# Packing the edge-sort one-hot to the number of groups a batch can fill, with the spare payload rows zeroed once

A Trainium2 kernel in raw Bass, reviewed for correctness before it was run.

## The reference

~~~python
import numpy as np
import jax
import jax.numpy as jnp
def _softmax(x, axis=-1):
    return jax.nn.softmax(x, axis=axis)
def _gelu(x):
    return jax.nn.gelu(x, approximate=True)
def _silu(x):
    return jax.nn.silu(x)
def _sigmoid(x):
    return jax.nn.sigmoid(x)
def _layernorm(x, axis=-1, eps=1e-05):
    m = jnp.mean(x, axis=axis, keepdims=True)
    v = jnp.var(x, axis=axis, keepdims=True)
    return (x - m) / jnp.sqrt(v + eps)
def _scatter_add(tgt, idx, src, axis=0):
    return tgt.at[idx].add(src)
def _segment_sum(src, seg, n):
    return jax.ops.segment_sum(src, seg, n)
kernel_name = 'mk_gnn_resnorm_d1_gnn_r8_c74cbb'
def setup_inputs(seed: int=0):
    np.random.seed(seed)
    _w = jnp.asarray
    def _rec_inputs():
        import jax
        import jax.numpy as jnp
        _gk = jax.random.key(seed)
        x = -0.0003713 + 1 * jax.random.normal(jax.random.fold_in(_gk, 1), (6250, 256), jnp.float32)
        src = jax.random.randint(jax.random.fold_in(_gk, 2), (100000,), 0, 6250, jnp.int32)
        dst = jnp.minimum((6250 * jax.random.uniform(jax.random.fold_in(_gk, 3), (100000,)) ** 2.0).astype(jnp.int32), 49999)
        _o = jnp.argsort(dst, stable=True)
        src = src[_o]
        dst = dst[_o]
        edge_attr_64 = 0.000189758 + 1.00013 * jax.random.normal(jax.random.fold_in(_gk, 12), (100000, 64), jnp.float32)
        return (x, src, dst, edge_attr_64)
    x, src, dst, edge_attr_64 = _rec_inputs()
    def _L0_gnn_setup():
        import jax, jax.numpy as jnp
        import numpy as np
        N_NODES = 6250
        N_EDGES = 100000
        NODE_IN = 256
        EDGE_OUT = 64
        GLOBAL_IN = 128
        NODE_OUT = 256
        HIDDEN = 512
        N_GRAPHS = 64
        key = jax.random.key(seed)
        ks = jax.random.split(key, 8)
        x = jax.random.normal(ks[0], (N_NODES, NODE_IN), dtype=jnp.float32)
        edge_index = jax.random.randint(ks[1], (2, N_EDGES), 0, N_NODES, dtype=jnp.int64)
        edge_attr = jax.random.normal(ks[2], (N_EDGES, EDGE_OUT), dtype=jnp.float32)
        u = jax.random.normal(ks[3], (N_GRAPHS, GLOBAL_IN), dtype=jnp.float32)
        batch = jnp.sort(jax.random.randint(ks[4], (N_NODES,), 0, N_GRAPHS, dtype=jnp.int64))
        in_dim = NODE_IN + EDGE_OUT + GLOBAL_IN
        b1s = 1.0 / np.sqrt(in_dim)
        b2s = 1.0 / np.sqrt(HIDDEN)
        W1 = jax.random.uniform(ks[5], (in_dim, HIDDEN), dtype=jnp.float32, minval=-b1s, maxval=b1s)
        b1 = jnp.zeros((HIDDEN,), dtype=jnp.float32)
        W2 = jax.random.uniform(ks[6], (HIDDEN, NODE_OUT), dtype=jnp.float32, minval=-b2s, maxval=b2s)
        b2 = jnp.zeros((NODE_OUT,), dtype=jnp.float32)
        return {'x': x, 'edge_index': edge_index, 'edge_attr': edge_attr, 'u': u, 'batch': batch, 'W1': W1, 'b1': b1, 'W2': W2, 'b2': b2}
    _L0_gnn_all = _L0_gnn_setup()
    _L0_gnn_in = {k: v for k, v in _L0_gnn_all.items() if k in ('u', 'W1', 'b1', 'W2', 'b2')}
    del _L0_gnn_all
    return {'x': x, 'src': src, 'dst': dst, 'edge_attr_64': edge_attr_64, 'L0_gnn_u': _L0_gnn_in['u'], 'L0_gnn_W1': _L0_gnn_in['W1'], 'L0_gnn_b1': _L0_gnn_in['b1'], 'L0_gnn_W2': _L0_gnn_in['W2'], 'L0_gnn_b2': _L0_gnn_in['b2']}
def reference(x, src, dst, edge_attr_64, L0_gnn_u, L0_gnn_W1, L0_gnn_b1, L0_gnn_W2, L0_gnn_b2):
    import jax
    import jax.numpy as jnp
    def _L0_gnn_ref(x, edge_index, edge_attr, u, batch, W1, b1, W2, b2):
        import jax, jax.numpy as jnp
        import numpy as np
        N_NODES = 6250
        N_EDGES = 100000
        NODE_IN = 256
        EDGE_OUT = 64
        GLOBAL_IN = 128
        NODE_OUT = 256
        HIDDEN = 512
        N_GRAPHS = 64
        n = x.shape[0]
        src = edge_index[0]
        sums = jax.ops.segment_sum(edge_attr, src, num_segments=n)
        counts = jax.ops.segment_sum(jnp.ones((edge_attr.shape[0],), edge_attr.dtype), src, num_segments=n)
        edge_attr_agg = sums / jnp.maximum(counts, 1.0)[:, None]
        u_expanded = u[batch]
        combined = jnp.concatenate([x, edge_attr_agg, u_expanded], axis=1)
        h = jax.nn.relu(combined @ W1 + b1)
        return h @ W2 + b2
    edge_index = jnp.stack([src, dst])
    batch0 = jnp.zeros((6250,), jnp.int32)
    x = _layernorm(x + _L0_gnn_ref(x, edge_index, edge_attr_64, L0_gnn_u, batch0, L0_gnn_W1, L0_gnn_b1, L0_gnn_W2, L0_gnn_b2), axis=-1)
    return x
_drawn_inputs = setup_inputs
def setup_inputs(seed=0):
    import zlib
    import numpy as np
    out = dict(_drawn_inputs(seed))
    spreads = {'L0_gnn_b1': (0.0, 0.1), 'L0_gnn_b2': (0.0, 0.1)}
    factors = {}
    for name, (base, spread) in spreads.items():
        noise = np.random.default_rng([zlib.crc32(name.encode()), seed]).standard_normal(out[name].shape)
        drawn = base * np.exp(spread * noise) if base else spread * noise
        out[name] = jnp.asarray(drawn.astype(out[name].dtype))
    for name, factor in factors.items():
        out[name] = (out[name] * factor).astype(out[name].dtype)
    return out
~~~

## The kernel before

This version passed the check below.

Parts that the change does not touch are left out, as marked.

~~~python
from contextlib import ExitStack
import concourse.bass as bass
from concourse import mybir
F32 = mybir.dt.float32
F32R = mybir.dt.float32r
BF16 = mybir.dt.bfloat16
I16 = mybir.dt.int16
I32 = mybir.dt.int32
U32 = mybir.dt.uint32
U16 = mybir.dt.uint16
U8 = mybir.dt.uint8
ALU = mybir.AluOpType
ACT = mybir.ActivationFunctionType
AX = mybir.AxisListType
P = 128
NODES, DIM = 6250, 256
EDGES, FEAT = 100000, 64
HID = 512
EPS = 1e-5
NP = 125
COLS = NODES // NP
BUCKETS = COLS // 2
ROW = FEAT + 1
XPART = 112
KX = DIM // P
KH = HID // P
FULL = EDGES // P
PART_ROWS = EDGES - FULL * P
BT = 3
CB = 6
CT = BT * CB
PITCH = [FEAT + 2 * h for h in range(3)]
PLANE_AT = CT * PITCH[1]
EDGE_COLS = 2 * PLANE_AT + CT * PITCH[2]
CHUNKS = -(-(FULL + 1) // CT)
TILES = CHUNKS * CT
BATCHES = CHUNKS * CB
HALF_S = CB // 2
HALF_C = CHUNKS // 2
GROUP = 4
SLOTS = GROUP
assert (BT * P + BUCKETS * (GROUP - 1)) // GROUP <= P
MOST_GROUPS = (BT * P + BUCKETS * (GROUP - 1)) // GROUP
PLANE = FEAT + 2
PART = 3 * PLANE
NODE = PLANE + FEAT
GROW = SLOTS * PART
LAST_EDGES = [sum(P if t < FULL - (CHUNKS - 1) * CT else PART_ROWS if t == FULL - (CHUNKS - 1) * CT else 0
                  for t in range(s, CT, CB)) for s in range(CB)]
MOST_ROWS = (CHUNKS - 1) * CB * MOST_GROUPS + sum((n + BUCKETS * (GROUP - 1)) // GROUP for n in LAST_EDGES)
SUPERS = (MOST_ROWS + BUCKETS * (P - 1)) // P
SUPER_PAIRS = -(-SUPERS // 2)
ZERO_SUPER = 2 * SUPER_PAIRS
TRASH = (ZERO_SUPER + 2) * P
TRASH_SLOTS = CB
ZTRASH = TRASH + TRASH_SLOTS * P
CLEARS = BUCKETS + 1
SORT_ROWS = ZTRASH + CLEARS * P
SPARE = P - MOST_GROUPS
SUPER_COLS = -(-SUPERS // P)
PLACES = SLOTS * P
OWN = 1024
assert MOST_GROUPS * GROUP < OWN
E1 = BUCKETS + 1
SOON = 24
MAGIC = 12582912.0
CLEAR_BATCHES = BATCHES - SOON
CLEAR_LAST = CLEARS * P - (SPARE - 1) * CLEAR_BATCHES
assert 0 < CLEAR_LAST <= CLEAR_BATCHES
FAR = 1.0e6
FAR_ROW = 65000.0
BIN = BUCKETS * CT
TILE_BIN = BUCKETS * CB
BANK_COLS = 512 // ROW
PAIR_BANKS = -(-BUCKETS // BANK_COLS)
BANKS = 2 * PAIR_BANKS
PSUM_BUFS = 3
PAIR_BUFS = 8
HOT_BUFS = 4
BODY = 2 * PAIR_BUFS
UNUSED = 512 - (BUCKETS - (PAIR_BANKS - 1) * BANK_COLS) * ROW
FILLERS = 17
SUP_TURNS = SUPER_PAIRS // PAIR_BUFS
PLACES_AT_ONCE = 4
assert 2 * SUPER_PAIRS - SUP_TURNS * BODY <= PLACES_AT_ONCE
ACT_SLOT = SLOTS - 1
ACT_OF = 4
ACT_TURN = BODY // ACT_OF * (ACT_OF - 1)
def act_slots(k):
    return k // ACT_OF * (ACT_OF - 1) + min(k % ACT_OF, ACT_OF - 1)
TURN = 3
TURNS = CHUNKS // TURN
assert CHUNKS == TURNS * TURN + 2
X_FIRST = 3
WHERE_CHUNK = 30
X_LAST = COLS - CHUNKS - X_FIRST
LOOK = 11
LOOKS = -(-(BATCHES - SOON) // LOOK)
assert LOOKS + 3 <= CHUNKS and LOOK <= SOON and X_FIRST % TURN == 0
X_COLS = 10
X_PIECES = COLS // X_COLS
X_PIECE = X_COLS * DIM
B2_AHEAD = 3
Z_BUFS = 3
assert X_PIECES * X_COLS == COLS and X_COLS % 2 == 0 and X_COLS // 2 >= B2_AHEAD
STEPS = COLS // 2
PAIR = 10
PAIRS = STEPS // PAIR
NW = 2 * NP
def build(nc, x, src, attr, u, w1, b1, w2, b2, out):
    sorted_rows = nc.dram_tensor("sorted_rows", [SORT_ROWS, GROW], BF16, kind="Internal").ap()
    first_d = nc.dram_tensor("first_d", [BATCHES, E1], U8, kind="Internal").ap()
    jump_d = nc.dram_tensor("jump_d", [BATCHES, E1], U16, kind="Internal").ap()
    clear_d = nc.dram_tensor("clear_d", [CLEARS * P], U32, kind="Internal").ap()
    where_d = nc.dram_tensor("where_d", [2, SUPER_COLS * P], I32, kind="Internal").ap()
# ... lines 116 to 121 left out
    with ctx:
        def sb(name, shape, dt=F32):
            return ctx.enter_context(nc.sbuf_tensor(name, shape, dt))
        def edge_sb(name, shape, dt=F32):
            return edge_ctx.enter_context(nc.sbuf_tensor(name, shape, dt))
        def pb(name, shape, dt=F32):
            return ctx.enter_context(nc.psum_tensor(name, shape, dt))
        def sem(name):
            return ctx.enter_context(nc.semaphore(name))
# ... lines 131 to 152 left out
        tri = edge_sb("tri", [P, P], BF16)
        tri_strict = edge_sb("tri_strict", [P, P], BF16)
        ones = edge_sb("ones", [P, P], BF16)
        group_size = edge_sb("group_size", [P, P], BF16)
        place_of = edge_sb("place_of", [P, PLACES], I16)
        pos = edge_sb("pos", [P, TILES])
        picked = edge_sb("picked", [P, SOON])
        node_at = edge_sb("node_at", [P, TILES])
        idx = edge_sb("idx", [P, BATCHES], U32)
        zidx = edge_sb("zidx", [P, CLEARS], U32)
        zero_rows = edge_sb("zero_rows", [P, GROW], BF16)
        attr_buf = [edge_sb(f"attr_buf{a}", [P, EDGE_COLS]) for a in range(TURN)]
        perm_all = edge_sb("perm", [P, CB * BT * PLACES // 2])
        perm = [perm_all[:, s * BT * PLACES // 2:(s + 1) * BT * PLACES // 2].bitcast(BF16).rearrange(
            "p (t w) -> p t w", w=PLACES) for s in range(CB)]
        payload_all = edge_sb("payload", [P, CB * GROW // 2])
        payload = [payload_all[:, s * GROW // 2:(s + 1) * GROW // 2].bitcast(BF16) for s in range(CB)]
        lane_i = edge_sb("lane_i", [P, 1], I32)
        lane = edge_sb("lane", [P, 2])
        trash_i = edge_sb("trash_i", [P, BATCHES], I32)
        trash = edge_sb("trash", [P, BATCHES])
        ztrash_i = edge_sb("ztrash_i", [P, CLEARS], I32)
        ztrash = edge_sb("ztrash", [P, CLEARS])
        super_i = edge_sb("super_i", [P, SUPER_COLS], I32)
        super_f = edge_sb("super_f", [P, SUPER_COLS])
        one_chunk = edge_sb("one_chunk", [P, 2 * CHUNKS - 1], BF16)
        groups_b = edge_sb("groups_b", [P, CB, BUCKETS], BF16)
# ... lines 180 to 199 left out
            return bass.AP(halves.tensor, 2 * t * FEAT + 1,
                           [list(halves.ap[0]), [2 * (PLANE_AT + 2 * t), 3], [2, PLANE]])
        H_AT = (COLS * KH * NP * 4 - CHUNKS * BIN * 2) // 4
        in_bucket = pre[:, H_AT:COLS * KH * NP].bitcast(BF16)
        def scratch(at, n):
            return perm_all[:, at * TILES:at * TILES + n]
        src_i = scratch(0, TILES).bitcast(I32)
        src_f = scratch(1, TILES)
        work = scratch(2, TILES)
        node_p = scratch(3, TILES)
        node_c = scratch(4, TILES)
        bucket = payload_all[:, 0:TILES // 2].bitcast(BF16)
        assert 5 * TILES <= CB * BT * PLACES // 2 and TILES <= CB * GROW
        EARLY = X_FIRST * KH * NP
        def early(at, n):
            return pre[:, EARLY + at:EARLY + at + n]
        w1u = early(0, HID)
        x_first = early(HID, X_FIRST * DIM)
        first = pre[:, H_AT - BATCHES * E1 // 4:H_AT].bitcast(U8)
        jumps_at = H_AT - BATCHES * E1 // 4 - BATCHES * E1 // 2
        jumps = pre[:, jumps_at:jumps_at + BATCHES * E1 // 2].bitcast(U16)
        assert all((c + X_FIRST + 1) * KH * NP <= jumps_at + (SOON + (c - 1) * LOOK) * E1 // 2 for c in range(1, LOOKS + 1))
        assert (LOOKS + X_FIRST + 1) * KH * NP <= H_AT - BATCHES * E1 // 4
        made_at = EARLY + HID + X_FIRST * DIM
        def making(at, n):
# ... lines 225 to 228 left out
        row_of = making(TILE_BIN + 3 * CB * E1, CB * (1 + E1)).rearrange("p (s b) -> p s b", s=CB)
        assert made_at + TILE_BIN + 3 * CB * E1 + CB * (1 + E1) <= jumps_at
        assert MOST_GROUPS < 256 and SORT_ROWS < FAR_ROW < 65536
        xs = sb("xs", [P, COLS * DIM])
        z = [weights_z[:, b * 2 * DIM:(b + 1) * 2 * DIM] for b in range(Z_BUFS)]
        assert Z_BUFS * 2 * DIM == HID + KH * DIM
        w2r = [sb(f"w2_{part}", [P, KH * DIM], F32R) for part in ("high", "low")]
        w1er = [sb(f"w1e_{part}", [P, HID], F32R) for part in ("high", "low")]
        h_ctx = ExitStack()
        sup_pair = [h_ctx.enter_context(nc.sbuf_tensor(f"sup{k}", [P, 2, SLOTS, PART], BF16)) for k in range(PAIR_BUFS)]
        sup = [sup_pair[k // 2][:, k % 2, :, :] for k in range(BODY)]
        onehot = [h_ctx.enter_context(nc.sbuf_tensor(f"onehot{k}", [P, SLOTS, 2 * P], BF16)) for k in range(HOT_BUFS)]
        apart = [h_ctx.enter_context(nc.sbuf_tensor(f"apart{k}", [P, 2 * P], BF16)) for k in range(2)]
# ... lines 242 to 290 left out
        s_b2 = sem("s_b2")
        s_bias_p = sem("s_bias_p")
        s_bias = sem("s_bias")
        s_attr = [sem(f"s_attr{a}") for a in range(TURN)]
        s_rest = sem("s_rest")
        s_low = sem("s_low")
        s_aux = sem("s_aux")
        s_rank_p = sem("s_rank_p")
        s_pos = sem("s_pos")
        s_perm = sem("s_perm")
        s_sorted = sem("s_sorted")
        s_pay = sem("s_pay")
        s_sent = [sem(f"s_sent{s}") for s in range(CB)]
        s_x = [sem(f"s_x{a}") for a in range(TURN)]
        s_xt_p = sem("s_xt_p")
        s_xt = sem("s_xt")
        s_pre_p = sem("s_pre_p")
        s_pre = sem("s_pre")
        s_sup = [sem(f"s_sup{k}") for k in range(PAIR_BUFS)]
        s_hot = [sem(f"s_hot{k}") for k in range(HOT_BUFS)]
        s_apart = sem("s_apart")
        s_added = sem("s_added")
        s_table = sem("s_table")
        s_xs = [sem(f"s_xs{k}") for k in range(X_PIECES)]
        s_xb = sem("s_xb")
# ... lines 316 to 340 left out
        PSUM_FREE = PSUM_BUFS
        PERM_FREE = CB
        CONSTS = 18 + SLOTS
        SUP_FREE = BODY
        block = ctx.enter_context(nc.Block())
        @block.sync
        def _(sp):
# ... lines 348 to 369 left out
            for a in range(TURN):
                load_x(a, a)
            sp.wait_ge(s_clear, 1)
            for k in range(2):
                sp.dma_start(sorted_rows[(ZERO_SUPER + k) * P:(ZERO_SUPER + k + 1) * P, :], zero_rows[:, :]
# ... lines 375 to 391 left out
            sp.dma_start(idx[MOST_GROUPS:P - 1, SOON:BATCHES],
                         clear_d[0:whole].rearrange("(p j) -> p j", p=SPARE - 1)).then_inc(s_clear_in, 16)
            sp.dma_start(idx[P - 1:P, SOON:SOON + CLEAR_LAST], clear_d[whole:CLEARS * P].unsqueeze(0)
                         ).then_inc(s_clear_in, 16)
# ... lines 396 to 465 left out
        def _(pool):
            nc.gpsimd.memset(src_i[:, FULL:TILES], 0).then_inc(s_fill, 1)
            nc.gpsimd.memset(ones[:, :], 1.0).then_inc(s_const, 1)
            nc.gpsimd.memset(tri[:, :], 1.0).then_inc(s_const, 1)
            nc.gpsimd.memset(tri_strict[:, :], 1.0).then_inc(s_const, 1)
            nc.gpsimd.memset(ident[:, :], 0.0).then_inc(s_const, 1)
            pool.wait_ge(s_const, 4)
            nc.gpsimd.affine_select(out=tri[:, :], in_=tri[:, :], compare_op=ALU.is_ge, fill=0.0,
                                    base=0, pattern=[[1, P]], channel_multiplier=-1).then_inc(s_const, 1)
            nc.gpsimd.affine_select(out=tri_strict[:, :], in_=tri_strict[:, :], compare_op=ALU.is_ge, fill=0.0,
                                    base=-1, pattern=[[1, P]], channel_multiplier=-1).then_inc(s_const, 1)
            nc.gpsimd.affine_select(out=ident[:, :], in_=ident[:, :], compare_op=ALU.not_equal, fill=1.0,
                                    base=0, pattern=[[-1, P]], channel_multiplier=1).then_inc(s_const, 1)
            nc.gpsimd.memset(one_chunk[:, :], 0.0).then_inc(s_const, 1)
            pool.wait_ge(s_const, 8)
            nc.gpsimd.affine_select(out=tri[:, :], in_=tri[:, :], compare_op=ALU.not_equal, fill=-float(OWN),
                                    base=0, pattern=[[-1, P]], channel_multiplier=1).then_inc(s_const, 1)
            nc.gpsimd.memset(one_chunk[:, CHUNKS - 1:CHUNKS], 1.0).then_inc(s_const, 1)
            nc.gpsimd.memset(group_size[:, :], 0.0).then_inc(s_const, 1)
            nc.gpsimd.memset(zeros[:, :], 0.0).then_inc(s_const, 1)
            nc.gpsimd.memset(eps_col[:, :], EPS).then_inc(s_const, 1)
            nc.gpsimd.iota(lane_i[:, :], pattern=[[0, 1]], base=0, channel_multiplier=1).then_inc(s_const, 1)
            nc.gpsimd.iota(trash_i[:, :].rearrange("p (a s) -> p a s", s=TRASH_SLOTS),
                           pattern=[[0, BATCHES // TRASH_SLOTS], [P, TRASH_SLOTS]], base=TRASH,
                           channel_multiplier=1).then_inc(s_const, 1)
            nc.gpsimd.iota(ztrash_i[:, :], pattern=[[P, CLEARS]], base=ZTRASH, channel_multiplier=1).then_inc(s_const, 1)
            nc.gpsimd.iota(super_i[:, :], pattern=[[1, SUPER_COLS]], base=0, channel_multiplier=SUPER_COLS).then_inc(s_const, 1)
            for r in range(SLOTS):
                nc.gpsimd.iota(place_of[:, r * P:(r + 1) * P], pattern=[[GROUP, P]], base=r - OWN,
                               channel_multiplier=0).then_inc(s_const, 1)
            nc.gpsimd.iota(node_of[:, :], pattern=[[1, 2 * P]], base=1, channel_multiplier=0).then_inc(s_const, 1)
            nc.gpsimd.memset(zero_rows[:, :], 0.0).then_inc(s_clear, 1)
            pool.wait_ge(s_const, CONSTS)
            nc.gpsimd.affine_select(out=group_size[:, :], in_=group_size[:, :], compare_op=ALU.not_equal, fill=float(GROUP),
                                    base=0, pattern=[[-1, P]], channel_multiplier=1).then_inc(s_clear, 1)
            for a in range(TURN):
                nc.gpsimd.memset(attr_buf[a][:, CT * FEAT:CT * FEAT + 2], 0.0).then_inc(s_clear, 1)
                for h in range(1, 3):
                    nc.gpsimd.memset(plane(a, h)[:, :, FEAT:PLANE], 0.0).then_inc(s_clear, 1)
            pool.wait_ge(s_clear, 2 + 3 * TURN)
            for a in range(TURN):
                nc.gpsimd.memset(plane(a, 2)[:, :, FEAT:FEAT + 1], 1.0).then_inc(s_clear, 1)
            for n in range(BATCHES):
                s = n % CB
                if n == 0:
                    pool.wait_ge(s_idx, 1)
                if n == SOON:
                    pool.wait_ge(s_clear_in, 3 * 16)
                    pool.wait_ge(s_idx, 4)
                if n > SOON and (n - SOON) % LOOK == 0:
                    pool.wait_ge(s_idx, 4 + (n - SOON) // LOOK)
                pool.wait_ge(s_pay, n + 1 + PSUM_FREE)
                pool.indirect_dma_start(
                    out=sorted_rows, out_offset=bass.IndirectOffsetOnAxis(ap=idx[:, n:n + 1], axis=0),
                    in_=payload[s][:, :], in_offset=None).then_inc(s_sent[s], 16)
            pool.wait_ge(s_w2, (2 + KH) * 16)
            for high, whole in ((w1er[0], w1e_raw[:, :]), (w2r[0], w2_raw[:, :])):
                nc.gpsimd.tensor_copy(high[:, :], whole).then_inc(s_w_hi, 1)
            nc.gpsimd.memset(w1er[1][:, :].bitcast(F32), 0.0).then_inc(s_w_hi, 1)
            for n, (low, whole, high) in enumerate(((w1er[1][0:FEAT, :], w1e_raw[0:FEAT, :], w1er[0][0:FEAT, :]),
                                                    (w2r[1][:, :], w2_raw[:, :], w2r[0][:, :]))):
                pool.wait_ge(s_w_hi, 3)
                nc.gpsimd.tensor_tensor(low, whole, high.bitcast(F32), ALU.subtract).then_inc(s_w_lo, 1)
            pool.wait_ge(s_b2, 16)
            def add_b2(g):
                if g % (X_COLS // 2) == 0:
                    pool.wait_ge(s_xs[g // (X_COLS // 2)], 2 * 16)
                for c in range(2 * g, 2 * g + 2):
                    column_x = xs[0:NP, c * DIM:(c + 1) * DIM]
# ... lines 535 to 537 left out
            def low_hidden(g, b):
                for c in range(2):
                    at, end = c * KH * NP, (c + 1) * KH * NP
                    pool.wait_ge(s_relu, g * 2 + c + 1)
                    nc.gpsimd.tensor_tensor(h_r[b][1][:, at:end], pre[:, g * KH * NW + at:g * KH * NW + end],
                                            h_r[b][0][:, at:end].bitcast(F32), ALU.subtract).then_inc(s_h_lo, 1)
            pool.sem_inc(s_h_lo, 4)
            for g in range(STEPS):
                low_hidden(g, g % 2)
                if g + B2_AHEAD < STEPS:
                    add_b2(g + B2_AHEAD)
        @block.scalar
        def _(act):
            act.sem_inc(s_pay, PSUM_FREE)
            def node_column(a, c):
                nc.scalar.copy(plane(a, 1)[:, :, FEAT + 1:FEAT + 2], node_at[:, bass.ds(c * CT, CT)].unsqueeze(2)
                               ).then_inc(s_aux, 1)
            def evacuate(c, s, first=False):
                if not first:
                    act.wait_ge(s_sent[s], c * 16)
                act.wait_ge(s_sorted, c * CB + (s + 1 + PERM_FREE))
                nc.scalar.copy(payload[s][:, :].rearrange("p (r w) -> p r w", w=PART), slots_p[s % PSUM_BUFS]).then_inc(s_pay, 1)
            def save_xt(d, a, b=0):
                act.wait_ge(s_xt_p, d + 1)
                nc.scalar.copy(xt[a][:, :, :], xt_p[b].rearrange("p (k n) -> p k n", n=NP)).then_inc(s_xt, 1)
            def save_pre(d, b=0):
                act.wait_ge(s_pre_p, d + 2)
                act.sem_inc(s_own_act, 1)
                for k in range(KH):
                    last = nc.scalar.activation(pre[:, bass.ds(d * (KH * NP) + k * NP, NP)], pre_p[b][:, k * NP:(k + 1) * NP],
                                                ACT.Identity, bias=hid_bias[:, k:k + 1])
                last.then_inc(s_pre, 1)
            def chunk(c, a, first=False, ahead=True):
                for s in range(CB):
# ... lines 572 to 578 left out
                    evacuate(c, s, first)
                    if s == 1 and ahead:
                        node_column((a + 1) % TURN, c + 1)
            act.sem_inc(s_pre_p, 1)
            act.wait_ge(s_const, 1)
            nc.scalar.activation(shift[:, 0, 0:1], ones[:, 0:1], ACT.Identity, bias=1.0)
            act.wait_ge(s_bias_p, 1)
            act.wait_ge(s_b1, 16)
            for k in range(KH):
                nc.scalar.activation(hid_bias[:, k:k + 1], bias_p[:, k:k + 1], ACT.Identity, bias=b1_col[:, k:k + 1]
                                     ).then_inc(s_bias, 1)
            act.wait_ge(s_bias, KH)
            save_xt(0, 0)
            for d in range(1, X_FIRST):
                save_xt(d, d)
                save_pre(d - 1)
            save_pre(X_FIRST - 1)
            act.wait_ge(s_node, 10)
            act.wait_ge(s_clear, 2 + 4 * TURN)
            node_column(0, 0)
            for a in range(TURN):
                chunk(a, a, first=(a == 0))
            with act.Fori(1, TURNS) as m:
                for a in range(TURN):
                    chunk(m * TURN + a, a)
            chunk(CHUNKS - 2, 0)
            chunk(CHUNKS - 1, 1, ahead=False)
            for n in range(1, X_LAST):
                d = COLS - X_LAST + n
                save_xt(d, d % TURN, n % 2)
                save_pre(d - 1, (n - 1) % 2)
            save_pre(COLS - 1, (X_LAST - 1) % 2)
            def super_turn(m, count=BODY):
                for k in range(count):
# ... lines 613 to 615 left out
                    if k % 2 == 0:
                        act.wait_ge(s_sup[k // 2], m * 16 + 16)
                    act.wait_ge(s_added, m * BODY + (k + 1 + SUP_FREE - HOT_BUFS))
                    nc.scalar.activation(apart[n % 2][:, :], node_of[:, :], ACT.Abs, scale=-1.0,
                                         bias=place_in[k][:, ACT_SLOT, :]).then_inc(s_apart, 1)
                    act.wait_ge(s_apart, m * ACT_TURN + (n + 1))
                    nc.scalar.activation(onehot[k % HOT_BUFS][:, ACT_SLOT, :], apart[n % 2][:, :], ACT.Relu, scale=-1.0,
                                         bias=1.0).then_inc(s_hot[k % HOT_BUFS], 1)
# ... lines 624 to 626 left out
            def save_aggt(g, b):
                act.wait_ge(s_aggt_p, g + (1 + PAIR))
                act.wait_ge(s_h_p, g + 1)
                nc.scalar.copy(aggt[b][:, :], aggt_p[b]).then_inc(s_aggt, 1)
            def relu(g, b):
                act.wait_ge(s_hsum, g * 2 + (2 + 4))
                act.wait_ge(s_y, g + 1)
                act.sem_inc(s_own_act, 1)
                nc.scalar.activation(h_r[b][0][:, :], pre[:, bass.ds(g * (KH * NW), KH * NW)], ACT.Relu).then_inc(s_h, 1)
                act.wait_ge(s_h, g + 1)
                act.sem_inc(s_own_act, 1)
                for c in range(2):
                    half = pre[:, bass.ds(g * (KH * NW) + c * (KH * NP), KH * NP)]
                    nc.scalar.activation(half, half, ACT.Relu).then_inc(s_relu, 1)
            def deviation(g, b):
                act.wait_ge(s_mv, g * 2 + 2)
                nc.scalar.activation(std[0:NP, b, :], mv[0:NP, b, :, 1], ACT.Sqrt,
                                     bias=eps_col[0:NP, :]).then_inc(s_std, 1)
            def normalize(g, b):
                act.wait_ge(s_shift, g + 1)
                whole = z[g % Z_BUFS]
                for c in range(2):
# ... lines 649 to 666 left out
        def _(pe):
            pe.sem_inc(s_sorted, PERM_FREE)
            pe.sem_inc(s_pre, 1)
            def transpose_x(d, x_rows, b=0):
                for k in range(KX):
                    last = nc.tensor.transpose(xt_p[b][:, k * NP:(k + 1) * NP], x_rows[:, k * P:(k + 1) * P],
                                               ident[0:NP, 0:NP])
                last.then_inc(s_xt_p, 1)
            def first_layer_x(d, a, b=0, others=0):
                pe.wait_ge(s_xt, d + 1)
                pe.wait_ge(s_pre, d + (1 - others))
                for k in range(KH):
                    for c in range(KX):
                        last = nc.tensor.matmul(pre_p[b][:, k * NP:(k + 1) * NP], w1x[:, c, k * P:(k + 1) * P],
                                                xt[a][:, c, :], start=(c == 0), stop=(c == KX - 1))
                last.then_inc(s_pre_p, 1)
            def keep_going(n):
                for k in range(n):
# ... lines 685 to 690 left out
            for k in range(KH):
                last = nc.tensor.matmul(bias_p[:, k:k + 1], w1u[:, k * P:(k + 1) * P], u_col[:, :],
                                        start=True, stop=True)
            last.then_inc(s_bias_p, 1)
            def transpose_first(d):
                transpose_x(d, x_first[0:NP, d * DIM:(d + 1) * DIM])
# ... lines 697 to 701 left out
            transpose_first(1)
            pe.wait_ge(s_bucket, 2 + BUCKETS)
            for c in range(HALF_C):
                count(c)
            pe.wait_ge(s_bucket, 2 + 2 * BUCKETS)
            for c in range(HALF_C, CHUNKS):
                last = count(c)
            last.then_inc(s_count, 1)
            first_layer_x(1, 1)
            transpose_first(2)
# ... lines 712 to 716 left out
            for k in range(CB - 1):
                last = nc.tensor.matmul(
                    before_p[0:CHUNKS, k + 1:CB, :], ones[0:CHUNKS, 0:CHUNKS],
                    groups_b[0:CHUNKS, k, :].unsqueeze(1).to_broadcast([CHUNKS, CB - 1 - k, BUCKETS]),
                    start=False, stop=(k == CB - 2))
            last.then_inc(s_prefix, 1)
            def rank(c):
                hots = in_bucket[:, bass.ds(c * BIN, BIN)]
                nc.tensor.matmul(rank_p, tri[:, :], hots, start=True, stop=False)
                for t in range(1, BT):
                    nc.tensor.matmul(rank_p[:, t * TILE_BIN:BIN], ones[:, :], hots[:, 0:(BT - t) * TILE_BIN],
                                     start=False, stop=False)
                begin = first_b[:, :, :].rearrange("c b s -> c (b s)").unsqueeze(1).to_broadcast([P, BT, TILE_BIN])
                nc.tensor.matmul(rank_p.rearrange("p (t n) -> p t n", t=BT),
                                 group_size[:, bass.ds(c, 1)].to_broadcast([P, P]), begin,
                                 start=False, stop=True).then_inc(s_rank_p, 1)
            def sort_batch(c, a, s):
                pe.wait_ge(s_perm, c * CB + (s + 1))
                pe.wait_ge(s_pay, c * CB + (s + 1))
                if s % HALF_S == 0:
                    pe.wait_ge(s_low, c * 2 + (s // HALF_S + 1))
                for r in range(SLOTS):
                    for t in range(BT):
                        places = perm[s][:, t, r * P:(r + 1) * P]
                        last = nc.tensor.matmul(slot_p[s % PSUM_BUFS][r].rearrange("p (h f) -> p h f", f=PLANE), places,
                                                parts(a, t * CB + s), start=(t == 0 and r % 2 == 0),
                                                stop=(t == BT - 1 and r % 2 == 1))
                last.then_inc(s_sorted, 1)
            def chunk(c, m, a, ranks=True, first=False):
                pe.wait_ge(s_aux, c + 1)
                for s in range(CB - 2):
                    sort_batch(c, a, s)
                pe.wait_ge(s_pos, c + 2 if ranks else CHUNKS)
                if first:
                    pe.wait_ge(s_x[a], m * 32 + 32)
                    transpose_x(c + X_FIRST, x_stage[a][0:NP, :])
# ... lines 753 to 760 left out
                sort_batch(c, a, CB - 2)
                sort_batch(c, a, CB - 1)
                if ranks:
                    pe.wait_ge(s_xt, c + (2 + X_FIRST))
                    rank(c + 2)
            pe.wait_ge(s_clear, 2 + 4 * TURN)
            pe.wait_ge(s_xt, X_FIRST)
            pe.wait_ge(s_place, 1)
            rank(0)
            first_layer_x(2, 2)
            pe.wait_ge(s_pos, 1)
            rank(1)
            for a in range(TURN):
                chunk(a, 0, a, first=(a == 0))
            with pe.Fori(1, TURNS) as m:
                for a in range(TURN):
                    chunk(m * TURN + a, m, a)
            chunk(CHUNKS - 2, TURNS, 0, ranks=False)
            chunk(CHUNKS - 1, TURNS, 1, ranks=False)
            pe.wait_ge(s_pay, BATCHES - 2 + PSUM_FREE)
            pe.sem_inc(s_added, SUP_FREE)
            def clear_table(k):
                nc.tensor.matmul(table_p[k], zeros[:, :], zeros[:, 0:1].to_broadcast([P, table_p[k].shape[1]]),
                                 start=True, stop=False)
            for n in range(1, X_LAST):
# ... lines 786 to 789 left out
                first_layer_x(d - 1, (d - 1) % TURN, (n - 1) % 2, others=min(n - 1, 1))
            pe.wait_ge(s_pay, BATCHES + PSUM_FREE)
            for k in range(2, BANKS - 2):
                clear_table(k)
# ... lines 794 to 805 left out
            def super_turn(m, regs, count=BODY):
                for k in range(count):
# ... lines 808 to 811 left out
                    for r in range(SLOTS):
# ... lines 813 to 818 left out
                        if r == 1 and k % PLACES_AT_ONCE == 2 and count == BODY:
                            following = k - 2 + PLACES_AT_ONCE
                            find_tables(regs[following % BODY:following % BODY + PLACES_AT_ONCE], m * BODY + following)
                    last.then_inc(s_added, 1)
            find_tables(table_regs[0:PLACES_AT_ONCE], 0)
            with pe.Fori(0, SUP_TURNS) as m:
# ... lines 825 to 827 left out
            for k in range(BANKS):
                last = nc.tensor.matmul(table_p[k][:, 0:1], zeros[:, :], zeros[:, 0:1], start=False, stop=True)
            last.then_inc(s_table, 1)
            pe.wait_ge(s_agg, 2)
            for k in range(FILLERS):
# ... lines 833 to 838 left out
            def transpose_means(g, b):
# ... lines 840 to 842 left out
                for c in range(2):
                    both = mean_parts[g // 2 % 2][0:NP, g % 2 * 2 + c, :, :].rearrange("p s f -> p (s f)")
                    last = nc.tensor.transpose(aggt_p[b][:, c * NP:(c + 1) * NP], both.bitcast(F32), ident[0:NP, 0:NP])
                last.then_inc(s_aggt_p, 1)
            def first_layer_edges(g, b):
                pe.wait_ge(s_aggt, g + 1)
# ... lines 849 to 851 left out
                for k in range(KH):
# ... lines 853 to 855 left out
                    last = nc.tensor.matmul(h_p[b][:, at:at + NW], w1er[1][:, k * P:(k + 1) * P], aggt[b][:, :],
                                            start=False, stop=True)
                last.then_inc(s_h_p, 1)
            def second_layer(g, b):
                if g == 0:
# ... lines 861 to 863 left out
                for part in range(2):
                    for c in range(2):
                        if part == 1:
                            pe.wait_ge(s_h_lo, g * 2 + (c + 1 + 4))
                        for k in range(KH):
                            at = (c * KH + k) * NP
                            for w_part in range(2 - part):
                                last = nc.tensor.matmul(y_p[b][0:NP, c * DIM:(c + 1) * DIM],
# ... lines 872 to 874 left out
                                                        stop=(c == part == 1 and k == KH - 1))
                last.then_inc(s_y, 1)
            transpose_means(0, 0)
            transpose_means(1, 1)
# ... lines 879 to 886 left out
        def _(dve):
# ... lines 888 to 907 left out
            dve.wait_ge(s_node, 7)
            nc.vector.tensor_copy(bucket[:, 0:FULL], src_f[:, 0:FULL]).then_inc(s_bucket, 1)
            nc.vector.tensor_copy(bucket[0:PART_ROWS, FULL:FULL + 1], src_f[0:PART_ROWS, FULL:FULL + 1]).then_inc(s_bucket, 1)
            dve.wait_ge(s_bucket, 2)
            hots = in_bucket.rearrange("p (n b s) -> p n b s", b=BUCKETS, s=CB)
            for h in range(0, CHUNKS, HALF_C):
                for b in range(BUCKETS):
                    nc.vector.tensor_scalar(hots[:, h * BT:(h + HALF_C) * BT, b, :],
                                            bucket.rearrange("p (n s) -> p n s", s=CB)[:, h * BT:(h + HALF_C) * BT, :],
                                            float(b), None, ALU.is_equal).then_inc(s_bucket, 1)
            nc.vector.scalar_tensor_tensor(work, src_f, -2.0, node_c, ALU.mult, ALU.add).then_inc(s_node, 1)
            dve.wait_ge(s_node, 8)
# ... lines 920 to 990 left out
            def find_rows(k, lo, hi):
                dve.wait_ge(s_place_in[min(k, 1)], 2 * 16)
                dve.wait_ge(s_pick, 5 + 2 * k)
                n = (hi - lo) * E1
                nc.vector.scalar_tensor_tensor(chosen[:, 0:n], first[:, lo * E1:hi * E1], lane[:, 0:1],
                                               jumps[:, lo * E1:hi * E1], ALU.is_le, ALU.mult).then_inc(s_pick, 1)
                dve.wait_ge(s_pick, 6 + 2 * k)
                nc.vector.tensor_reduce(picked[:, 0:hi - lo], chosen[:, 0:n].rearrange("p (j b) -> p j b", b=E1),
                                        AX.X, ALU.add).then_inc(s_pick, 1)
                dve.wait_ge(s_pick, 7 + 2 * k)
                rows = P if k == 0 else MOST_GROUPS
                nc.vector.scalar_tensor_tensor(idx[0:rows, lo:hi], picked[0:rows, 0:hi - lo], lane[0:rows, 0:1],
                                               trash[0:rows, lo:hi], ALU.add, ALU.min).then_inc(s_idx, 1)
            place(0)
            def find_places(c, s):
                dve.wait_ge(s_pos, c + 1)
                dve.wait_ge(s_sorted, c * CB + (s + 1))
                for t in range(BT):
                    last = nc.vector.tensor_scalar(perm[s][:, t, :], place_of[:, :],
                                                   pos[:, bass.ds(c * CT + (t * CB + s), 1)], None, ALU.is_equal)
                last.then_inc(s_perm, 1)
            def chunk(c, a, loaded, look=None):
                ahead = (a + 1) % TURN
                find_places(c, 0)
                if loaded is not None:
                    rest(0, ahead, loaded)
                find_places(c, 1)
                if c == 0:
                    low_part(0, 1, 0)
                if loaded is not None:
                    low_part(c + 1, 0, ahead)
# ... lines 1022 to 1083 left out
            def super_turn(m, count=BODY):
                for k in range(count):
# ... lines 1086 to 1088 left out
                    for r in range(SLOTS if k % ACT_OF == ACT_OF - 1 else ACT_SLOT):
                        last = nc.vector.tensor_scalar(onehot[k % HOT_BUFS][:, r, :], node_of[:, :], place_in[k][:, r, :],
                                                       None, ALU.is_equal)
                    last.then_inc(s_hot[k % HOT_BUFS], 1)
            with dve.Fori(0, SUP_TURNS) as m:
                super_turn(m)
# ... lines 1095 to 1178 left out
_INS = ["x", "src", "edge_attr_64", "L0_gnn_u", "L0_gnn_W1", "L0_gnn_b1", "L0_gnn_W2", "L0_gnn_b2"]
def kernel(**inputs):
# ... lines 1181 to 1186 left out
    for name in _INS:
        a = _np.ascontiguousarray(inputs[name])
        arrays[f"in_{name}"] = a
        args.append(nc.dram_tensor(f"in_{name}", a.shape, _mybir.dt.from_np(a.dtype), kind="ExternalInput").ap())
    out = nc.dram_tensor("out_0", (NODES, DIM), F32, kind="ExternalOutput").ap()
# ... lines 1192 to 1195 left out
~~~

## The change

A batch of edges can fill at most 114 groups, so the one-hot that sorts it needs 114 places per slot and not 128. The change packs the four slots of each tile at a pitch of `MOST_GROUPS`, which shortens the Vector comparison from 512 to 456 columns per tile. TensorE still loads full 128-column weights; the last 14 run into the next slot, and the output partitions they make are ignored. ScalarE evacuates only 114 partitions, while the 14 spare payload rows that clear DRAM are zeroed once at the start.

~~~diff
--- before.py
+++ after.py
@@ -56,10 +56,12 @@
 ZTRASH = TRASH + TRASH_SLOTS * P
 CLEARS = BUCKETS + 1
 SORT_ROWS = ZTRASH + CLEARS * P
 SPARE = P - MOST_GROUPS
+SPARE_FROM = MOST_GROUPS // 32 * 32
 SUPER_COLS = -(-SUPERS // P)
-PLACES = SLOTS * P
+PLACES = SLOTS * MOST_GROUPS
+PERM = -(-(BT * PLACES + SPARE) // 4) * 4
 OWN = 1024
 assert MOST_GROUPS * GROUP < OWN
 E1 = BUCKETS + 1
 SOON = 24
@@ -161,11 +163,11 @@
         idx = edge_sb("idx", [P, BATCHES], U32)
         zidx = edge_sb("zidx", [P, CLEARS], U32)
         zero_rows = edge_sb("zero_rows", [P, GROW], BF16)
         attr_buf = [edge_sb(f"attr_buf{a}", [P, EDGE_COLS]) for a in range(TURN)]
-        perm_all = edge_sb("perm", [P, CB * BT * PLACES // 2])
-        perm = [perm_all[:, s * BT * PLACES // 2:(s + 1) * BT * PLACES // 2].bitcast(BF16).rearrange(
-            "p (t w) -> p t w", w=PLACES) for s in range(CB)]
+        perm_all = edge_sb("perm", [P, CB * PERM // 2])
+        perm = [perm_all[:, s * PERM // 2:(s + 1) * PERM // 2].bitcast(BF16) for s in range(CB)]
+        perm_ends = perm_all[:, :].bitcast(BF16).rearrange("p (s w) -> p s w", w=PERM)[:, :, BT * PLACES:PERM]
         payload_all = edge_sb("payload", [P, CB * GROW // 2])
         payload = [payload_all[:, s * GROW // 2:(s + 1) * GROW // 2].bitcast(BF16) for s in range(CB)]
         lane_i = edge_sb("lane_i", [P, 1], I32)
         lane = edge_sb("lane", [P, 2])
@@ -208,9 +210,9 @@
         work = scratch(2, TILES)
         node_p = scratch(3, TILES)
         node_c = scratch(4, TILES)
         bucket = payload_all[:, 0:TILES // 2].bitcast(BF16)
-        assert 5 * TILES <= CB * BT * PLACES // 2 and TILES <= CB * GROW
+        assert 5 * TILES <= CB * PERM // 2 and TILES <= CB * GROW
         EARLY = X_FIRST * KH * NP
         def early(at, n):
             return pre[:, EARLY + at:EARLY + at + n]
         w1u = early(0, HID)
@@ -299,8 +301,10 @@
         s_pos = sem("s_pos")
         s_perm = sem("s_perm")
         s_sorted = sem("s_sorted")
         s_pay = sem("s_pay")
+        s_spare_places = sem("s_spare_places")
+        s_spare = sem("s_spare")
         s_sent = [sem(f"s_sent{s}") for s in range(CB)]
         s_x = [sem(f"s_x{a}") for a in range(TURN)]
         s_xt_p = sem("s_xt_p")
         s_xt = sem("s_xt")
@@ -490,9 +494,9 @@
                            channel_multiplier=1).then_inc(s_const, 1)
             nc.gpsimd.iota(ztrash_i[:, :], pattern=[[P, CLEARS]], base=ZTRASH, channel_multiplier=1).then_inc(s_const, 1)
             nc.gpsimd.iota(super_i[:, :], pattern=[[1, SUPER_COLS]], base=0, channel_multiplier=SUPER_COLS).then_inc(s_const, 1)
             for r in range(SLOTS):
-                nc.gpsimd.iota(place_of[:, r * P:(r + 1) * P], pattern=[[GROUP, P]], base=r - OWN,
+                nc.gpsimd.iota(place_of[:, r * MOST_GROUPS:(r + 1) * MOST_GROUPS], pattern=[[GROUP, MOST_GROUPS]], base=r - OWN,
                                channel_multiplier=0).then_inc(s_const, 1)
             nc.gpsimd.iota(node_of[:, :], pattern=[[1, 2 * P]], base=1, channel_multiplier=0).then_inc(s_const, 1)
             nc.gpsimd.memset(zero_rows[:, :], 0.0).then_inc(s_clear, 1)
             pool.wait_ge(s_const, CONSTS)
@@ -504,8 +508,11 @@
                     nc.gpsimd.memset(plane(a, h)[:, :, FEAT:PLANE], 0.0).then_inc(s_clear, 1)
             pool.wait_ge(s_clear, 2 + 3 * TURN)
             for a in range(TURN):
                 nc.gpsimd.memset(plane(a, 2)[:, :, FEAT:FEAT + 1], 1.0).then_inc(s_clear, 1)
+            pool.wait_ge(s_bucket, 2 + 2 * BUCKETS)
+            pool.wait_ge(s_clear, 2 + 4 * TURN)
+            nc.gpsimd.memset(payload_all[SPARE_FROM:P, :], 0.0).then_inc(s_spare, 1)
             for n in range(BATCHES):
                 s = n % CB
                 if n == 0:
                     pool.wait_ge(s_idx, 1)
@@ -555,9 +562,10 @@
             def evacuate(c, s, first=False):
                 if not first:
                     act.wait_ge(s_sent[s], c * 16)
                 act.wait_ge(s_sorted, c * CB + (s + 1 + PERM_FREE))
-                nc.scalar.copy(payload[s][:, :].rearrange("p (r w) -> p r w", w=PART), slots_p[s % PSUM_BUFS]).then_inc(s_pay, 1)
+                nc.scalar.copy(payload[s][0:MOST_GROUPS, :].rearrange("p (r w) -> p r w", w=PART),
+                               slots_p[s % PSUM_BUFS][0:MOST_GROUPS]).then_inc(s_pay, 1)
             def save_xt(d, a, b=0):
                 act.wait_ge(s_xt_p, d + 1)
                 nc.scalar.copy(xt[a][:, :, :], xt_p[b].rearrange("p (k n) -> p k n", n=NP)).then_inc(s_xt, 1)
             def save_pre(d, b=0):
@@ -595,8 +603,9 @@
             save_pre(X_FIRST - 1)
             act.wait_ge(s_node, 10)
             act.wait_ge(s_clear, 2 + 4 * TURN)
             node_column(0, 0)
+            act.wait_ge(s_spare, 1)
             for a in range(TURN):
                 chunk(a, a, first=(a == 0))
             with act.Fori(1, TURNS) as m:
                 for a in range(TURN):
@@ -736,9 +745,9 @@
                 if s % HALF_S == 0:
                     pe.wait_ge(s_low, c * 2 + (s // HALF_S + 1))
                 for r in range(SLOTS):
                     for t in range(BT):
-                        places = perm[s][:, t, r * P:(r + 1) * P]
+                        places = perm[s][:, t * PLACES + r * MOST_GROUPS:t * PLACES + r * MOST_GROUPS + P]
                         last = nc.tensor.matmul(slot_p[s % PSUM_BUFS][r].rearrange("p (h f) -> p h f", f=PLANE), places,
                                                 parts(a, t * CB + s), start=(t == 0 and r % 2 == 0),
                                                 stop=(t == BT - 1 and r % 2 == 1))
                 last.then_inc(s_sorted, 1)
@@ -769,8 +778,9 @@
             rank(0)
             first_layer_x(2, 2)
             pe.wait_ge(s_pos, 1)
             rank(1)
+            pe.wait_ge(s_spare_places, 1)
             for a in range(TURN):
                 chunk(a, 0, a, first=(a == 0))
             with pe.Fori(1, TURNS) as m:
                 for a in range(TURN):
@@ -1000,14 +1010,15 @@
                 dve.wait_ge(s_pick, 7 + 2 * k)
                 rows = P if k == 0 else MOST_GROUPS
                 nc.vector.scalar_tensor_tensor(idx[0:rows, lo:hi], picked[0:rows, 0:hi - lo], lane[0:rows, 0:1],
                                                trash[0:rows, lo:hi], ALU.add, ALU.min).then_inc(s_idx, 1)
+            nc.vector.memset(perm_ends, 0.0).then_inc(s_spare_places, 1)
             place(0)
             def find_places(c, s):
                 dve.wait_ge(s_pos, c + 1)
                 dve.wait_ge(s_sorted, c * CB + (s + 1))
                 for t in range(BT):
-                    last = nc.vector.tensor_scalar(perm[s][:, t, :], place_of[:, :],
+                    last = nc.vector.tensor_scalar(perm[s][:, t * PLACES:(t + 1) * PLACES], place_of[:, :],
                                                    pos[:, bass.ds(c * CT + (t * CB + s), 1)], None, ALU.is_equal)
                 last.then_inc(s_perm, 1)
             def chunk(c, a, loaded, look=None):
                 ahead = (a + 1) % TURN
~~~

## The check

The check is the build for the chip, then a run in the instruction-level simulator with its race detector on. The run must end, and the outputs must be finite and agree with the reference within bounds. The ways it can end:

A. it passes
B. a data race: two accesses to the same memory (SBUF, PSUM or DRAM) that nothing orders, a PSUM bank conflict among them
C. a semaphore race: a wait that different increments can meet, or an increment or clear that is not ordered with a wait and can change what the wait sees
D. deadlock or hang: instructions wait on each other for ever, whether the build finds the cycle, the simulator stops, or the run times out
E. NaN or inf turns up in an output or on the way
F. wrong values: finite, but they differ from the reference by more than the check allows
G. a read of memory that was never written or still holds another tile's data, or an access out of bounds
H. the build refuses the kernel: no space, an operand or instruction that the hardware rules do not allow, or a check of the builder such as low-precision accumulation
I. the chip stops the program with an error

## The review, before the run

Numbers first. `MOST_GROUPS` = (384 + 75) // 4 = 114, `SPARE` = 14, `SPARE_FROM` = 96, `PLACES` = 456 and `PERM` = 1384 bf16, which is 692 fp32 words per batch slot.

**Window reads of `perm`.** PE reads `t * PLACES + r * MOST_GROUPS` plus 128 columns.
- The furthest window is t=2, r=3: 912 + 342 + 128 = 1382, which is within 1384, so no read crosses into another batch's buffer.
- Windows that run into the next slot or tile read columns the same `find_places` wrote before its single `s_perm` increment.
- Columns 1368–1381 come from the `perm_ends` memset, and PE waits `s_spare_places` before its first chunk.
- The extra weights only affect PSUM partitions 114–127. ScalarE no longer reads those, and they stay finite.

**Reuse of `perm`.** `find_places` still waits `s_sorted` at batch+1 against a credit of 6. All windows stay inside the six-deep slot, so the old accounting holds.

**`perm_ends` against the scratch aliases.** This place deserves the least trust.
- The ends lie at fp32 words 684, 1376, 2068, 2760, 3452 and 4144, each 8 wide. The first five fall in `src_i`, `src_f`, `work`, `node_p` and `node_c`.
- The memset comes before `place(0)`, whereas the earlier kernel's first write to `perm` came after an `s_pos` wait.
- In the code shown, the scratch computation is on DVE and precedes the memset in program order. The prefix exchange with PE (`s_count`, `s_prefix`) lies between them.
- `place` runs for every later chunk after `perm` has overwritten the scratch, so it cannot depend on scratch. The exact last reader is in omitted lines, so some doubt remains.

**Payload rows.** Pool zeroes `payload_all[SPARE_FROM:P, :]`, partitions 96–127 over all columns.
- `bucket` aliases this memory. The two DVE copies into it and its DVE readers make 2 + 25 + 25 = 52 increments, and Pool waits `s_bucket` at `2 + 2 * BUCKETS` = 52.
- Partitions 96–113 are rewritten by ScalarE, which waits `s_spare` before its first `evacuate`.
- The scatter reads 128 partitions after an `s_pay` wait. That increment follows ScalarE's `s_spare` wait, so the zeros are ordered before the DMA.
- Nothing writes rows 114–127 again, so they stay zero for every later batch. The clearing addresses in `idx` still receive zeros, as before.

**Cycles.** Pool's new waits need only early DVE work and its own `s_clear` total: 2 + 9 + 3 = 14 = `2 + 4 * TURN`. PE's new wait is on a DVE memset placed ahead of `place(0)`, and PE already waits for `place(0)` through `s_pos` before `rank(1)`. ScalarE's wait needs only Pool. No loop closes.

**Indices and values.** `place_of` holds `4g + r - OWN` at column `r*114+g`. The window for slot r starts at column r*114, so partition g still receives position 4g+r. The largest group is 113. The number of iotas and `CONSTS` are unchanged. Edges with far positions still match nothing.

**PSUM.** The start and stop flags, the 128-partition outputs and the `s_pay` credits are unchanged. Reading 114 partitions is a subset of what was written.

**Shapes and rules.** Window starts are multiples of 228 bytes, which suits bf16. The Trainium skill's PSUM and SBUF pages restrict GpSimd to SBUF and ask for element alignment; the partition-96 memset meets both. Slicing `slots_p[...][0:MOST_GROUPS]` on the leading dimension is ordinary.

**Space.** `5 * TILES` = 3960 ≤ 4152, so the assertion holds. Edge tensors after `place_of` and `perm` move down by up to about 1.9 KB, which changes what later tensors alias. On the visible allocation order, and assuming those tensors reuse the edge space, the weight copies still land on `attr_buf`. The gathers still land on `attr_buf`, `perm` and `payload`. All of these are finished by the existing `s_pay` and `s_sent` chain. Omitted tail allocations are the residual risk.

Chances: A 88%, B 5%, C 1%, D 1%, E 1%, F 1%, G 1%, H 2%, I 0%.

Forecast: A

## The result

The version passed the check. It also gave the right result on a Trainium2 chip.

## An earlier try

An earlier version of this change failed with a data race:

~~~text
RaceCondition: Serialization hazard (Pool instruction with Q7 core 6 writing SBUF partitions 96-111 then Pool instruction with Q7 core 0 writing SBUF partitions 96-111): the earlier instruction is Pool instruction #42 and engine Pool is only synchronized with Pool instructions through #39 when the current instruction issues; two Q7 cores both reading, or both writing, the same 16 SBUF partitions at the same time can corrupt data and hang the Pool engine (seen on trn2 hardware). Make the Pool engine wait for the earlier instruction's completion before it issues the current one.
Earlier instruction:
I-682 :  PL Memset out=[dt.float32@attr_buf2_set+2440:[[3600, 128], [68, 18]]] mode=Const constant=1065353216  update:S[s_clear]++1
Current instruction:
I-684 :  PL Memset wait:S[s_bucket]>=52 out=[dt.float32@payload_set+228096:[[2376, 32], [1, 2376]]] mode=Const constant=0  update:S[s_spare]++1
~~~

From that version to this one:

~~~diff
--- before.py
+++ after.py
@@ -504,18 +504,19 @@
                                     base=0, pattern=[[-1, P]], channel_multiplier=1).then_inc(s_clear, 1)
             for a in range(TURN):
                 nc.gpsimd.memset(attr_buf[a][:, CT * FEAT:CT * FEAT + 2], 0.0).then_inc(s_clear, 1)
                 for h in range(1, 3):
                     nc.gpsimd.memset(plane(a, h)[:, :, FEAT:PLANE], 0.0).then_inc(s_clear, 1)
             pool.wait_ge(s_clear, 2 + 3 * TURN)
             for a in range(TURN):
                 nc.gpsimd.memset(plane(a, 2)[:, :, FEAT:FEAT + 1], 1.0).then_inc(s_clear, 1)
             pool.wait_ge(s_bucket, 2 + 2 * BUCKETS)
+            pool.wait_ge(s_clear, 2 + 4 * TURN)
             nc.gpsimd.memset(payload_all[SPARE_FROM:P, :], 0.0).then_inc(s_spare, 1)
             for n in range(BATCHES):
                 s = n % CB
                 if n == 0:
                     pool.wait_ge(s_idx, 1)
                 if n == SOON:
                     pool.wait_ge(s_clear_in, 3 * 16)
                     pool.wait_ge(s_idx, 4)
                 if n > SOON and (n - SOON) % LOOK == 0:
~~~

## Which parts matter

Each of these was run through the same check:

- the change without its part at lines 494 to 508 (from `nc.gpsimd.iota(place_of[:, r * P:(r + 1) * P], pattern=[[GROUP, P]], b`) of the kernel before: was refused by the build ("IndexError: slice (Some(384), Some(512), None) for dimension 1 is out of range [0, 456] for [128, 456] /   line 1200, in kernel: build(nc, *args, out) /   line 469, in build: @block.gpsimd")
- the change without its part at lines 559 to 599 (from `nc.scalar.copy(payload[s][:, :].rearrange("p (r w) -> p r w", w=PART),`) of the kernel before: failed with a data race ("RaceCondition: Single-core race (core 0) / WRITE(payload) without proper synchronization with prior op WRITE(payload) which is Pool instruction #43, but this WRITE is only synchronized with Pool instructions through #42. / Prior Instruction I-685 :  PL Memset wait:S[s_clear]>=14 out=[dt.float32@payload_set+228096:[[2376, 32], [1, 2376]]] mode=Const constant=0  update:S[s_spare]++1")

## Why

The change holds because each new reader or writer of `perm`, `payload` and `place_of` has its own ordering, and the extra weight columns reach only rows that ScalarE no longer reads.

**Payload zeroing on Pool.** `nc.gpsimd.memset(payload_all[SPARE_FROM:P, :], 0.0)` covers partitions 96–127 and has three neighbours to be ordered against, besides the scatter below.
- Earlier DVE reads of `bucket`, which aliases `payload_all`: Pool waits `s_bucket` at `2 + 2 * BUCKETS` = 52, the full count of the visible increments.
- Pool's own earlier memsets: the new `pool.wait_ge(s_clear, 2 + 4 * TURN)` waits for 14, which includes the three `plane(a, 2)` memsets. The earlier try lacked this line and failed. Its two instructions write different buffers, `attr_buf2` and `payload`, so no bytes overlap. The detector objected because it has Q7 core 6 and Q7 core 0 both writing partitions 96–111. Pool was "only synchronized with Pool instructions through #39", and the `attr_buf2` memset is #42. The Trainium skill's GPSIMD Engine Reference says that consecutive Pool instructions are no barrier between the Q7 cores.
- ScalarE's writes of rows 96–113: `act.wait_ge(s_spare, 1)` precedes the first chunk. With the ScalarE part left out, the detector reported `WRITE(payload)` against Pool instruction #43, with ScalarE synchronised only through #42. That run removed the wait and the 114-row evacuation together. Rows 96–113 overlap either way, so dropping the wait alone should race too; not run.

**Scatter.** The indirect DMA reads all 128 rows of `payload[s]`. It waits `s_pay` at `n + 1 + PSUM_FREE`, which needs n+1 real evacuations beyond the credit of 3. Each of those follows ScalarE's `s_spare` wait. In the code shown, nothing writes rows 114–127 again, so the clearing addresses go on receiving zeros.

**Windows in `perm`.** With `MOST_GROUPS` = 114 and `PLACES` = 456, the last window starts at 912 + 342 = 1254 and ends at 1382, inside `PERM` = 1384. All other windows end in columns that the same `find_places` has written. Columns 1368–1381 come from `perm_ends`, which PE awaits through `s_spare_places`. Without the padding in `PERM`, the last window would run 14 columns past the 1368 of `perm[s]`. For all but the sixth buffer that is the next batch's memory, which `s_sorted` does not guard for this read. The build may well refuse such a slice first, as it did for `place_of`; not run.

**Surplus weights.** Columns 114–127 of a window give PSUM partitions 114–127 only. `slots_p[s % PSUM_BUFS][0:MOST_GROUPS]` leaves these out. Evacuating 128 rows would put sums made with the following slot's one-hot columns (for the last slot, the next tile's) into the rows that must stay zero; the run without that part stopped at the race first, so this effect was not shown.

**Positions.** `place_of` starts slot r at column `r * MOST_GROUPS` with the value `r - OWN` and steps by `GROUP`, so partition g of slot r still stands for position 4g + r. With the iota left at the old pitch, the build refused the slice 384–512 of a 456-column tensor.

**Scratch under `perm_ends`.** The ends overlay words of `src_i`, `src_f`, `work`, `node_p` and `node_c`. The race detector accepted the order and the outputs agreed, but the last scratch readers are in omitted lines. Whether `s_spare_places` is strictly needed beside `s_perm` is also open: both come from DVE, and no run drops it.

## On a chip

This version also gave the right result on a Trainium2 chip. A right result on a chip does not by itself rule out a timing hazard between the Q7 cores. The earlier try's tool message says that the Pool hazard it reports was seen on trn2 hardware, and the skill page on GpSimd reports stale reads between cores measured there.

## The review in hindsight

The forecast was right. The deciding steps were the window arithmetic to 1382 against 1384 and the payload chain: `s_bucket` at 52, then `s_spare`, then `s_pay`. The run without the ScalarE part bears out the `s_spare` link.

There is one real flaw. The review handled `pool.wait_ge(s_clear, 2 + 4 * TURN)` only under cycles: "Pool's new waits need only early DVE work and its own `s_clear` total". It never said what the wait protects, and the payload list named only `bucket`, ScalarE and the scatter as neighbours. The three `plane(a, 2)` memsets just above write partitions 96–127 of other buffers and are not covered by the previous `s_clear` wait of 2 + 9 = 11. The earlier try failed at the last of these, the `attr_buf2` memset, against the payload memset. The least trust went to `perm_ends`, while both recorded races involve the payload memset.

## What to carry to other kernels

When a GpSimd instruction on a subset of partitions is added, check the preceding Pool instructions on those partitions even if they write another buffer: by its message the detector refuses two Q7 cores both reading, or both writing, the same 16 partitions without a completion wait. When a constant region is filled once inside a buffer that other engines rewrite, and the fill and a rewrite overlap, as by rows here, give the first such rewrite a wait on that fill. When a packed pitch is narrower than the width read, compute the furthest read, pad inside the same buffer, and order a write of the pad before that read.
